# A change to a kernel

A Trainium2 kernel in raw Bass. Each change is traced through the code before it is run; then its result is given, and at the end why.

## The inputs

The reference program's inputs, by name, type and shape:

~~~text
L0_attn_x: float32 [2, 1024, 256]
L0_attn_slope_rate: float32 [16, 1, 1]
L0_attn_W_qkvu: float32 [1024, 256]
L0_attn_W_out: float32 [256, 256]
L0_ffn_wg: float32 [8, 256]
L0_ffn_sh_gate: float32 [512, 256]
L0_ffn_sh_up: float32 [512, 256]
L0_ffn_sh_down: float32 [256, 512]
L0_ffn_ex_gate: float32 [8, 512, 256]
L0_ffn_ex_up: float32 [8, 512, 256]
L0_ffn_ex_down: float32 [8, 256, 512]
L0_c: float32 [2, 256]
L0_wmod: float32 [256, 1536]
~~~

## The kernel

This version passes the check below. Parts that the changes do not touch are left out, as marked.

~~~python
import numpy as np
from contextlib import ExitStack
import concourse.bass as bass
from concourse import mybir
P = 128
B, S, D = 2, 1024, 256
KD = D // P
NH, DH = 16, 16
HP = P // DH
NT = B * S // P
NC = S // P
NE, FF, NSH = 8, 512, 8
KF = FF // P
TOP = 2
PIECE = KD * FF
NPIECE = 3
SLOT = 2 * NPIECE * PIECE
SHARED_AT = NE * SLOT + 4 * NH * P
NG = TOP * NT + NE - 1
ROW = 2 * D + 4
ACC = B * S + P
LN_EPS, RMS_EPS = 1e-5, 1e-6
QSTRIDE = 4
XPOOL = 3
RT_PICKED, RT_DONE = 17, 35
def build(nc, t):
    f32, bf16, i32, u32 = mybir.dt.float32, mybir.dt.bfloat16, mybir.dt.int32, mybir.dt.uint32
    ALU, ACT, AX = mybir.AluOpType, mybir.ActivationFunctionType, mybir.AxisListType
    ctx = ExitStack()
    with ctx:
        def sb(name, shape, dt=f32):
            return ctx.enter_context(nc.sbuf_tensor(name, shape, dt))
        def sem(name):
            return ctx.enter_context(nc.semaphore(name))
# ... lines 35 to 37 left out
        def in_att(n):
            at[0] += n
            return att[:, at[0] - n:at[0]]
        qT = in_att(KD * B * S).rearrange("p (k n) -> p k n", k=KD)
        uT = in_att(KD * B * S).rearrange("p (k n) -> p k n", k=KD)
# ... lines 43 to 76 left out
        tmp = sb("tmp", [P, 11 * 2 * D + D + ROW - 2 * D])
        used = [0]
        def carve(n, dt=f32):
            words = n if dt == f32 else n // 2
            used[0] += words
            return tmp[:, used[0] - words:used[0]] if dt == f32 else tmp[:, used[0] - words:used[0]].bitcast(dt)
        def two(n=D):
            return carve(2 * n).rearrange("p (a n) -> p a n", a=2)
        def two_t():
            return carve(2 * D).rearrange("p (a k n) -> p a k n", a=2, k=KD)
        xn = two()
        carve(ROW - 2 * D)
# ... lines 89 to 102 left out
        def stage(x, q):
            if isinstance(x, int):
                at_ = (x + 1) * SLOT + 2 * q * PIECE
                return wx[:, at_:at_ + 2 * PIECE].bitcast(f32)
            return wx[:].bitcast(f32)[:, bass.ds((x + 1) * (SLOT // 2) + q * PIECE, PIECE)]
        early_stage = qT.rearrange("p k n -> p (k n)")
        rt = wqkvu[:].rearrange("p k n -> p (k n)")
        rused = [0]
        def route(n, dt=f32):
            rused[0] += n
            a = rt[:, rused[0] - n:rused[0]]
            return a if dt == f32 else a.bitcast(dt)
        def route3(dt=f32):
            return route(NT * NE, dt).rearrange("p (t e) -> p t e", t=NT)
        lm, ex, pr, eq, pick, m1, m2, pr2, pos = (route3() for _ in range(9))
        gbw = [rt[:, i * D:(i + 1) * D] for i in range(2)]
# ... lines 119 to 125 left out
        slot_f = route(NG)
        slot_of = sb("slot_of", [1, NG], i32)
        wrow = sb("wrow", [P, B, NG])
        zer = sb("zer", [P, 2])
        dst_i = sb("dst_i", [P, NG], u32)
        ustrict = sb("ustrict", [P, P], bf16)
        onesb = sb("onesb", [P, P], bf16)
        rev = sb("rev", [P, NE])
        tok1 = sb("tok1", [P, NT])
        dummy = sb("spare", [P, 1])
        jt = sb("jt", [1, NG])
        cbc = h2s[:].rearrange("p t d -> p (t d)").bitcast(f32)[:, KD * 6 * D:KD * (6 * D + B * P)].rearrange(
            "p (k b n) -> p k b n", k=KD, b=B)
        wout = h2s[:].rearrange("p t d -> p (t d)").bitcast(f32)[:, KD * (6 * D + B * P):KD * (7 * D + B * P)].rearrange(
            "p (k n) -> p k n", k=KD)
        def diag_ap(t_, k):
            flat = t_.rearrange("p h n -> p (h n)")
            n0 = k * HP * P
            part = flat[:, n0:n0 + HP * P]
            return bass.AP(part.tensor, part.offset, [part.ap[0], [P + DH, HP], [1, DH]])
        ps = ctx.enter_context(nc.psum_tensor("ps", [P, 8, 512], f32))
        tabs = h2T.rearrange("p a k n -> p (a k n)")
        lag, causal, posn = tabs[:, 0:P], tabs[:, P:2 * P], tabs[:, 2 * P:3 * P + 1]
        early = sd.rearrange("p j h n -> p (j h n)").rearrange("p (a b c n) -> p a b c n", a=2, b=B, c=2)
        sgn, mag = early[:, 0], early[:, 1]
        def half(bank, at, n=P):
            return ps[:, bank, at:at + n]
        names = ("x w c mod z0 z1 lz v0 a0 v1 a1 v2 p2 v3 mc mr vm va st mv sdv rs nm xn tp he "
                 "qkp kh qkr qe ue "
                 "vp vr vb kp kd qd s sdm sg oe u umm kvv in_ sq y a r0 r x1 bs mv2 sd2 rc2 nm2 xn2 ha h h2 hi lo "
                 "tb hte lg le out cc ccb ge "
                 "cva cvd cvp fill ws wh wl rt rex rp sc1 sc2 mt2 "
                 "xt xe g u2 sl hh hi2 lo2 ht he2 yd ye acc gw gy meta0").split()
        s = {n: sem("s_" + n) for n in names}
        s_xg = [sem(f"s_xg{i}") for i in range(2)]
        s_st = [sem(f"s_st{i}") for i in range(2)]
        s_ld = [sem(f"s_ld{q}") for q in range(NPIECE)]
        s_qb = [sem(f"s_qb{i}") for i in range(2)]
        block = ctx.enter_context(nc.Block())
        def late(c, b, k):
            if k == 1:
                c, b = (c - 1, 1) if b == 0 else (c, 0)
            elif k == 2:
                c = c - 1
            if isinstance(c, int) and not (0 <= c < NC):
                return None
            return 2 * c + b, c + NC * b, b
        def steps(eng, step, ahead=None):
            for c in range(2):
                for b in range(2):
                    step(c, b)
            with eng.Fori(2, NC) as c:
                for b in range(2):
                    step(c, b)
            step(NC, 0)
            if ahead:
                ahead()
            step(NC, 1)
        def wait(eng, name, value):
            if not isinstance(value, int) or value > 0:
                eng.wait_ge(s[name] if isinstance(name, str) else name, value)
        def loop(eng, count, body):
            body(0)
            with eng.Fori(1, count) as i:
                body(i)
        def cols(tile):
            return bass.ts(tile, P)
        NF = NT + NG
        LO, MID, HI = 6, NT - 2, NT + 4
        LAST = HI + (NF - HI - 2) // 2 * 2
        def attention_over(e):
            e.wait_ge(s["le"], NT)
            e.wait_ge(s["lo"], NT)
            e.wait_ge(s["kvv"], KD * NT)
        def pipeline(eng, step, between=None, begin=-1):
            for f in range(-1, LO):
                if f >= begin:
                    step(f, f % 2)
                if between:
                    between(f)
            with eng.Fori(LO, MID, 2) as f:
                for j in range(2):
                    step(f + j, j, False)
            for f in range(MID, HI):
                step(f, f % 2)
            with eng.Fori(HI, LAST, 2) as f:
                for j in range(2):
                    step(f + j, j, True)
            for f in range(LAST, NF + 3):
                step(f, f % 2)
        def tile_at(f, k, p, routed):
            if isinstance(f, int):
                g = f - k
                return (g, g % 2, g >= NT) if 0 <= g < NF else None
            return f - k, (p - k) % 2, routed
        def inner_free(e, g, routed):
            if routed and not (isinstance(g, int) and g < NT + 2):
                wait(e, "ht", g - NT - 1)
            else:
                wait(e, "yd", g - 1)
        def place(g, p):
            c = (g - p) // 2
            return c + NC * p
        def weights(part, low):
            return low * NPIECE * PIECE + part * PIECE
        @block.sync
        def _(e):
            xin = t["x"].rearrange("(t p) d -> p t d", p=P)
            for g in range(4):
                e.dma_start(xres[:, 4 * g:4 * g + 4, :], xin[:, 4 * g:4 * g + 4, :]).then_inc(s["x"], 16)
            for q in range(NPIECE):
                e.dma_start(early_stage[:, q * PIECE:(q + 1) * PIECE], t["wexp"][NSH, :, q, :]).then_inc(s["ws"], 16)
            e.wait_ge(s["z0"], 2)
            zeros = qbd[0].rearrange("p k h n -> p (k h n)").bitcast(u32)
            rows = t["xg"].rearrange("(j p) d -> p j d", p=P)
            per = KD * HP * P * 2 // ROW
            nfill = 0
            for j in range(0, NG, per):
                m = min(per, NG - j)
                e.dma_start(rows[:, j:j + m, :], zeros[:, 0:m * ROW // 2].rearrange("p (j d) -> p j d", j=m)).then_inc(s["fill"], 16)
                nfill += 16
            e.dma_start(t["acc"][B * S:ACC, :], zeros[:, 0:D].bitcast(f32)).then_inc(s["fill"], 16)
            e.wait_ge(s["fill"], nfill + 16)
            def step(c, b):
                me = late(c, b, 0)
                if me is None:
                    return
                n, tile, _ = me
                if isinstance(c, int) and n == 0:
                    e.wait_ge(s["qe"], 2 * KD * NT // QSTRIDE)
                    e.wait_ge(s["z0"], 2)
                wait(e, "sg", 4 * n - 4)
                for h in range(HP):
                    rows = slice(h * DH, (h + 1) * DH)
                    e.dma_start(qbd[b][rows, :, h, :], qT[rows, :, cols(tile)]).then_inc(s_qb[b], 16)
            steps(e, step)
            def load_expert(x):
                for q in range(NPIECE):
                    if x:
                        e.wait_ge(s_ld[q], 16 * x)
                    e.dma_start(stage(x, q), t["wexp"][x, :, q, :]).then_inc(s_ld[q], 16)
            def load_rows(g, p, routed):
                if routed:
                    row = g - NT if isinstance(g, int) else e.snap(g - NT)
                    if isinstance(g, int) and g < NT + 2:
                        e.wait_ge(s["xe"], g - 1)
                    else:
                        wait(e, "meta0", g - 2 - NT + 1)
                    e.dma_start(xg[p].bitcast(u32).unsqueeze(1),
                                t["xg"].rearrange("(j p) d -> p j d", p=P)[:, bass.ds(row, 1), :]).then_inc(s_xg[p], 16)
                else:
                    if isinstance(g, int) and g < 2:
                        e.wait_ge(s["lo"], g + 1)
                        e.wait_ge(s["tp"], NT)
                    wait(e, "xe", g - 1)
                    e.dma_start(xg[p][:, 0:2 * D].unsqueeze(1), h2s[:, bass.ds(place(g, p), 1), 0:2 * D]).then_inc(s_xg[p], 16)
            def store_shared(g, p):
                wait(e, "ye", g + 1)
                e.dma_start(t["acc"][0:B * S, :].rearrange("(t p) d -> p t d", p=P)[:, bass.ds(place(g, p), 1), :],
                            yb[p].unsqueeze(1)).then_inc(s_st[p], 16)
            load_rows(0, 0, False)
            load_rows(1, 1, False)
            e.wait_ge(s["kh"], NT)
            e.wait_ge(s["qd"], NT)
            e.wait_ge(s["y"], NT)
            e.wait_ge(s["sg"], 4 * NT)
            load_expert(0)
            load_expert(1)
            e.wait_ge(s["lo"], NT)
            for x in range(NE):
                for g in range(2 * x + 2, 2 * x + 4):
                    if g < NT:
                        load_rows(g, g % 2, False)
                for g in range(2 * x - 4, 2 * x - 2):
                    if g >= 0:
                        store_shared(g, g % 2)
                if x + 2 < NE:
                    load_expert(x + 2)
            e.wait_ge(s["sc1"], 16 * NT)
            e.wait_ge(s["sc2"], 16 * NT)
            for g, done in ((0, 4), (1, 3), (2, None), (3, 2), (4, 1), (5, None)):
                load_rows(NT + g, g % 2, True)
                if done:
                    store_shared(NT - done, done % 2)
            end = NF - (NF - NT) % 2
            with e.Fori(NT + 6, end, 2) as g:
                for j in range(2):
                    load_rows(g + j, j, True)
            for g in range(end, NF):
                load_rows(g, g % 2, True)
            e.wait_ge(s["acc"], 16 * NG)
            for i in range(2):
                half_rows = slice(i * S, (i + 1) * S)
                e.dma_start(t["out"][half_rows, :], t["acc"][half_rows, :]).then_inc(s["out"], 16)
            e.wait_ge(s["out"], 32)
        @block.gpsimd
        def _(e):
            for b in range(2):
                e.memset(qbd[b], 0.0).then_inc(s["z0"], 1)
            for b in range(2):
                e.memset(vbd[b], 0.0).then_inc(s["z1"], 1)
            e.memset(kv, 0.0).then_inc(s["z1"], 1)
            for q in range(NPIECE):
                e.wait_ge(s["wh"], q + 1)
                at_ = SHARED_AT
                e.tensor_tensor(wx[:, at_ + weights(q, 1):at_ + weights(q, 1) + PIECE],
                                early_stage[:, q * PIECE:(q + 1) * PIECE],
                                wx[:, at_ + weights(q, 0):at_ + weights(q, 0) + PIECE], ALU.subtract).then_inc(s["wl"], 1)
            def step(c, b):
                if (me := late(c, b, 0)) is not None:
                    n, tile, _ = me
                    if isinstance(c, int) and n == 0:
                        e.wait_ge(s["qe"], 2 * KD * NT // QSTRIDE)
                        e.wait_ge(s["ue"], KD * NT // QSTRIDE)
                        e.wait_ge(s["p2"], 1)
                    wait(e, "sg", 4 * n - 4)
                    e.tensor_copy(kh[b], khT[:, :, cols(tile)]).then_inc(s["kh"], 1)
                    e.tensor_tensor(qdec[:, b], qT[:, :, cols(tile)], dq[:, :, :], ALU.mult).then_inc(s["qd"], 1)
                if (me := late(c, b, 1)) is not None:
                    n, tile, p = me
                    wait(e, "oe", n + 1)
                    if isinstance(c, int) and n == 0:
                        e.wait_ge(s["ue"], KD * NT // QSTRIDE)
                    wait(e, "a", n - 1)
                    e.tensor_tensor(yT[:, p], oT[:, p], uT[:, :, cols(tile)], ALU.mult).then_inc(s["y"], 1)
                if (me := late(c, b, 2)) is not None:
                    n, tile, p = me
                    wait(e, "xn2", n + 1)
                    e.tensor_tensor(xn2[:, p], xn2[:, p], modr[:, p, 2], ALU.mult).then_inc(s["ha"], 1)
                    wait(e, "ha", n + 1)
                    wait(e, "tb", n - 1)
                    wait(e, "hi", n - 1)
                    e.tensor_tensor(h2[:, p], xn2[:, p], modr[:, p, 1], ALU.add).then_inc(s["h2"], 1)
                    wait(e, "hi", n + 1)
                    wait(e, "h2", n + 1)
                    e.tensor_tensor(h2s[:, bass.ds(tile, 1), D:2 * D], h2[:, p:p + 1, :],
                                    h2s[:, bass.ds(tile, 1), 0:D], ALU.subtract).then_inc(s["lo"], 1)
            steps(e, step)
            attention_over(e)
            e.memset(dst_i[:], 0)
            def split_low(x):
                q = NPIECE - 1
                e.wait_ge(s["cva"], NPIECE * (x + 1))
                wait(e, "cvp", x)
                at_ = x * SLOT
                e.tensor_tensor(wx[:, at_ + weights(q, 1):at_ + weights(q, 1) + PIECE], stage(x, q),
                                wx[:, at_ + weights(q, 0):at_ + weights(q, 0) + PIECE], ALU.subtract).then_inc(s["cvp"], 1)
            def dispatch(which, tiles):
                for n in tiles:
                    e.indirect_dma_start(t["xg"], bass.IndirectOffsetOnAxis(ap=(idx1, idx2)[which][:, n:n + 1], axis=0),
                                         h2s[:, n, :].bitcast(u32), None).then_inc(s[("sc1", "sc2")[which]], 16)
# ... lines 377 to 394 left out
        def _(e):
# ... lines 396 to 399 left out
            NCONST = 144
# ... lines 401 to 481 left out
            def split_high(x, q):
                wait(e, "cvd", NPIECE * x)
                e.wait_ge(s_ld[q], 16 * x + 16)
                e.activation(wx[:, bass.ds(x * SLOT + weights(q, 0), PIECE)], stage(x, q), ACT.Copy).then_inc(s["cva"], 1)
            def step(f, p, routed=None):
                if (y := tile_at(f, 2, p, routed)) and y[2]:
                    g, q, _ = y
                    wait(e, "ht", g - NT + 1)
                    if not isinstance(g, int) or g >= NT + 2:
                        wait(e, "yd", g - 1)
                    e.activation(hsT[q], ps[:, 5, :].bitcast(bf16), ACT.Copy).then_inc(s["he2"], 1)
                if (y := tile_at(f, 2, p, routed)) and y[2]:
                    g, q, _ = y
                    wait(e, "meta0", g - NT + 1)
                    if not isinstance(g, int) or g >= NT + 2:
                        wait(e, "ye", g - 1)
                    e.activation(gbw[q].unsqueeze(1), modr[:, 0, 3:4, :], ACT.Copy,
                                 scale=wrow[:, 0, bass.ds(g - NT, 1)]).then_inc(s["gw"], 1)
                if (y := tile_at(f, 0, p, routed)):
                    g, q, _ = y
                    shared = not y[2]
                    wait(e, "g", g + 1)
                    wait(e, "hh", g - 1)
                    e.activation(sg[q], ps[:, 1 + 2 * q, :], ACT.Silu).then_inc(s["sl"], 1)
                    if shared and q == 1:
                        split_high((g - 1) // 2, 2)
                    elif shared and not (isinstance(g, int) and g == 0):
                        split_high(g // 2, 0)
                    wait(e, "hh", g + 1)
                    inner_free(e, g, y[2])
                    if isinstance(g, int) and g == 0:
                        e.wait_ge(s["a"], NT)
                    e.activation(hs[q][:, 0:FF], hf[q], ACT.Copy).then_inc(s["hi2"], 1)
                    if shared and q == 0 and not (isinstance(g, int) and g == 0):
                        split_high(g // 2, 1)
            def ahead():
                e.wait_ge(s["u"], NT)
                e.wait_ge(s["in_"], NT)
                step(-1, 1)
                step(0, 0)
            def extra(f):
                if f == -1:
                    e.wait_ge(s["rt"], 2)
                    e.activation(ex, lm, ACT.Exp).then_inc(s["rex"], 1)
                if f == 0:
                    split_high(0, 0)
                    split_high(0, 1)
            steps(e, step_attention, ahead)
            pipeline(e, step, extra, begin=1)
        @block.vector
        def _(e):
# ... lines 533 to 559 left out
            def normalise(i):
                for j in range(2):
                    n = 2 * i + j
                    wait(e, "tp", n - 1)
                    e.tensor_scalar(xn[:, j:j + 1, :], xres[:, bass.ds(n, 1), :], rs1[:, 1, bass.ds(n, 1)],
                                    rs1[:, 2, bass.ds(n, 1)], ALU.mult, ALU.add).then_inc(s["xn"], 1)
# ... lines 566 to 596 left out
            def scores(n, j):
                wait(e, "s", 4 * n + j + 1)
                wait(e, "sg", 4 * n + j - 3)
                e.tensor_tensor(sd[:, j], ps[:, 2 + j % 2, :].rearrange("p (h n) -> p h n", h=4),
                                decay[:, 4 * j:4 * j + 4, :], ALU.mult).then_inc(s["sdm"], 1)
# ... lines 602 to 642 left out
                        e.scalar_tensor_tensor(out=kv[:, p, k, :], in0=kv[:, p, k, :], scalar=bdec[:, k:k + 1],
                                               in1=um[:, k, :], op0=ALU.mult, op1=ALU.add).then_inc(s["kvv"], 1)
                if pr is not None:
                    wait(e, "nm2", m + 1)
                    wait(e, "h2", m - 1)
                    e.tensor_scalar(xn2[:, q:q + 1, :], xres[:, bass.ds(mt, 1), :], rs2[:, q, 3:4], rs2[:, q, 4:5],
                                    ALU.mult, ALU.add).then_inc(s["xn2"], 1)
            count = [0]
            def link(ins):
                ins.then_inc(s["rt"], 1)
                count[0] += 1
                e.wait_ge(s["rt"], count[0])
            def over(a):
                return a.unsqueeze(2).to_broadcast([P, NT, NE])
            def routing():
                revb = rev[:, :].unsqueeze(1).to_broadcast([P, NT, NE])
                yield link(e.tensor_reduce(mx, logit[:], AX.X, ALU.max))
                yield link(e.tensor_tensor(lm, logit[:], over(mx), ALU.subtract))
                e.wait_ge(s["rex"], 1)
                yield link(e.tensor_reduce(sm, ex, AX.X, ALU.add))
                yield link(e.reciprocal(rsm, sm))
                yield link(e.tensor_tensor(pr, ex, over(rsm), ALU.mult))
                def first_largest(probs, largest, mark, onehot):
                    yield link(e.tensor_reduce(largest, probs, AX.X, ALU.max))
                    yield link(e.tensor_tensor(eq, probs, over(largest), ALU.is_equal))
                    yield link(e.tensor_tensor(pick, eq, revb, ALU.mult))
                    yield link(e.tensor_reduce(mark, pick, AX.X, ALU.max))
                    yield link(e.tensor_tensor(onehot, revb, over(mark), ALU.is_equal))
                yield from first_largest(pr, p1, f1, m1)
                yield link(e.scalar_tensor_tensor(out=pr2, in0=m1, scalar=-2.0, in1=pr, op0=ALU.mult, op1=ALU.add))
                yield from first_largest(pr2, p2, f2, m2)
                yield link(e.tensor_tensor(picked, m1.rearrange("p t e -> p (t e)"), m2.rearrange("p t e -> p (t e)"), ALU.add))
                yield link(e.tensor_tensor(den, p1, p2, ALU.add))
                yield link(e.reciprocal(rden, den))
                meta = h2s[:, :, 2 * D:ROW].bitcast(f32)
                e.tensor_tensor(meta[:, :, 0], p1, rden, ALU.mult)
                e.tensor_copy(meta[:, :, 1], tok1[:])
                e.tensor_tensor(pool_w2[:, :, 0], p2, rden, ALU.mult)
                yield link(e.tensor_copy(pool_w2[:, :, 1], tok1[:]))
                e.wait_ge(s["rp"], 1)
                yield link(e.tensor_scalar(tiles_i, half(5, NT * NE, NE), float(P - 1), None, ALU.add))
                yield link(e.tensor_scalar(tiles_s, tiles_i, 7, None, ALU.arith_shift_right))
                yield link(e.tensor_copy(tiles_f, tiles_s))
                yield link(e.tensor_tensor_scan(tiles_end, ones[:, 0:NE], tiles_f, 0.0, ALU.mult, ALU.add))
                yield link(e.tensor_tensor(base, tiles_end, tiles_f, ALU.subtract))
                yield link(e.tensor_scalar(base, base, float(P), None, ALU.mult))
                yield link(e.tensor_tensor(pos, half(5, 0, NT * NE).rearrange("p (t e) -> p t e", t=NT),
                                     base.unsqueeze(1).to_broadcast([P, NT, NE]), ALU.add))
                yield link(e.tensor_tensor(eq, pos, m1, ALU.mult))
                e.tensor_reduce(mx, eq, AX.X, ALU.add)
                yield link(e.tensor_tensor(pick, pos, m2, ALU.mult))
                yield link(e.tensor_reduce(sm, pick, AX.X, ALU.add))
                e.tensor_copy(idx1, mx)
                yield link(e.tensor_copy(idx2, sm))
                yield link(e.tensor_tensor(gej[0:1], jt[:, :].unsqueeze(2).to_broadcast([1, NG, NE]),
                                     tiles_end[0:1].unsqueeze(1).to_broadcast([1, NG, NE]), ALU.is_ge))
                yield link(e.tensor_reduce(slot_f[0:1], gej[0:1], AX.X, ALU.add))
                yield link(e.tensor_scalar(slot_f[0:1], slot_f[0:1], float(NE - 1), float(SLOT), ALU.min, ALU.mult))
                yield link(e.tensor_copy(slot_of[:], slot_f[0:1]))
                assert count[0] == RT_DONE, count[0]
            def split_low(x, q):
                wait(e, "cvd", NPIECE * x)
                e.wait_ge(s["cva"], NPIECE * x + q + 1)
                if q == 1:
                    wait(e, "cvp", min(x, XPOOL) if isinstance(x, int) else XPOOL)
                e.tensor_tensor(wx[:, bass.ds(x * SLOT + weights(q, 1), PIECE)], stage(x, q),
                                wx[:, bass.ds(x * SLOT + weights(q, 0), PIECE)], ALU.subtract).then_inc(
                                    s["cvd"], 2 if q == 1 and isinstance(x, int) and x < XPOOL else 1)
            def step(f, p, routed=None):
                if (y := tile_at(f, -1, p, routed)):
                    g, q, _ = y
                    wait(e, "xt", g + 1)
                    wait(e, "u2", g - 1)
                    e.tensor_copy(xT[q].bitcast(u32), ps[:, 0, 0:D].bitcast(u32)).then_inc(s["xe"], 1)
                if (y := tile_at(f, -1, p, routed)) and y[2]:
                    g, q, _ = y
                    m = xg[q][:, 2 * D:ROW].bitcast(f32)
                    j = bass.ds(g - NT, 1)
                    wait(e, s_xg[q], 8 * (g - q) + 16)
                    wait(e, "meta0", g - NT)
                    e.tensor_scalar(zer[:, 0:1], m[:, 1:2], 0.0, dummy[:, 0:1], ALU.is_equal, ALU.mult).then_inc(s["ge"], 1)
                    e.tensor_scalar(wrow[:, 1, j], m[:, 1:2], float(S), m[:, 0:1], ALU.is_gt, ALU.mult).then_inc(s["ge"], 1)
                    wait(e, "ge", 2 * (g - NT + 1))
                    e.tensor_tensor(wrow[:, 0, j], m[:, 0:1], wrow[:, 1, j], ALU.subtract)
                    e.scalar_tensor_tensor(out=dst_i[:, j], in0=m[:, 1:2], scalar=-1.0, in1=zer[:, 0:1],
                                           op0=ALU.add, op1=ALU.add).then_inc(s["meta0"], 1)
                if (y := tile_at(f, 1, p, routed)):
                    g, q, _ = y
                    wait(e, "hi2", g + 1)
                    e.tensor_tensor(hs[q][:, FF:2 * FF], hf[q], hs[q][:, 0:FF], ALU.subtract).then_inc(s["lo2"], 1)
                if (y := tile_at(f, 0, p, routed)):
                    g, q, _ = y
                    shared = not y[2]
                    if shared and q == 1:
                        split_low((g - 1) // 2, 1)
                    wait(e, "u2", g + 1)
                    wait(e, "sl", g + 1)
                    e.tensor_tensor(hf[q], ps[:, 2 + 2 * q, :], sg[q], ALU.mult).then_inc(s["hh"], 1)
                    if shared and q == 0 and not (isinstance(g, int) and g == 0):
                        split_low(g // 2, 0)
                    if shared and q == 1 and not (isinstance(g, int) and g < 2 * XPOOL):
                        split_low((g - 1) // 2, 2)
                if (y := tile_at(f, 3, p, routed)):
                    g, q, _ = y
                    if y[2]:
                        r = g - NT
                        wait(e, "gw", r + 1)
                        e.scalar_tensor_tensor(out=gbw[q].unsqueeze(1), in0=modr[:, 1, 3:4, :], scalar=wrow[:, 1, bass.ds(r, 1)],
                                               in1=gbw[q].unsqueeze(1), op0=ALU.mult, op1=ALU.add).then_inc(s["gy"], 1)
                        wait(e, "yd", g + 1)
                        wait(e, "gy", g + 1)
                        if isinstance(g, int) and g < NT + 2:
                            e.wait_ge(s_st[q], 16 * NT // 2)
                        else:
                            wait(e, "acc", 16 * (g - 2 - NT + 1))
                        e.tensor_tensor(yb[q], ps[:, 6 + q, 0:D], gbw[q], ALU.mult).then_inc(s["ye"], 1)
                    else:
                        wait(e, s_st[q], 8 * (g - q))
                        wait(e, "yd", g + 1)
                        if isinstance(g, int) and g == 0:
                            e.wait_ge(s["h2"], NT)
                        e.tensor_tensor(yb[q], ps[:, 6 + q, 0:D], modr[:, q, 3, :], ALU.mult).then_inc(s["gy"], 1)
                        wait(e, "gy", g + 1)
                        e.tensor_tensor(yb[q].unsqueeze(1), yb[q].unsqueeze(1), xres[:, bass.ds(place(g, q), 1), :],
                                        ALU.add).then_inc(s["ye"], 1)
            def ahead():
                e.wait_ge(s["u"], NT)
                e.wait_ge(s["in_"], NT)
                e.wait_ge(s["kvv"], KD * NT)
                step(-1, 1)
                step(0, 0)
            steps(e, step_attention, ahead)
            attention_over(e)
            e.wait_ge(s["cc"], 64)
            todo = routing()
            share = {-1: 8, 0: 9, 1: 6, 2: 6, 3: 6, 4: 2, 5: 2}
            def extra(f):
                for _ in range(share[f]):
                    next(todo, None)
                if f == 0:
                    split_low(0, 0)
            pipeline(e, step, extra, begin=1)
            assert not list(todo)
        @block.tensor
        def _(e):
            e.wait_ge(s["mod"], 16)
            e.wait_ge(s["a0"], 1)
            for a in range(2):
                for k in range(KD):
                    for kk in range(KD):
                        ins = e.matmul(half(6, (a * KD + k) * B, B), wmod[:, kk, (a * KD + k) * P:(a * KD + k + 1) * P],
                                       cs[:, kk, :], start=kk == 0, stop=kk == KD - 1)
            ins.then_inc(s["mr"], 1)
            e.wait_ge(s["ccb"], 1)
            for b in range(B):
                for a in range(2):
                    for kk in range(KD):
                        ins = e.matmul(ps[:, 2 + 2 * b + a, :], cbc[:, kk, b, :],
                                       wmod[:, kk, 2 * D + 512 * a:2 * D + 512 * (a + 1)], start=kk == 0, stop=kk == KD - 1)
            ins.then_inc(s["mr"], 1)
            def turn(i):
                for j in range(2):
                    n = 2 * i + j
                    e.wait_ge(s["xn"], n + 1)
                    wait(e, "he", n - 1)
                    for k in range(KD):
                        ins = e.transpose(half(j, k * P), xn[:, j, k * P:(k + 1) * P], ident[:])
                    ins.then_inc(s["tp"], 1)
            loop(e, NT // 2, turn)
            e.wait_ge(s["w"], 48)
            e.wait_ge(s["he"], NT)
            e.wait_ge(s["vm"], 3 * B)
            def project(g):
                for j in range(3 * KD):
                    if not isinstance(g, int):
                        if j < 2 * KD:
                            e.wait_ge(s["qe"], 2 * KD * g - 2 * KD + j + 1)
                        else:
                            e.wait_ge(s["ue"], KD * g - KD + (j - 2 * KD) + 1)
                    col = j * P if j < 2 * KD else 3 * D + (j - 2 * KD) * P
                    for kk in range(KD):
                        ins = e.matmul(ps[:, j, :], wqkvu[:, kk, col:col + P], hT[:, kk, bass.ts(g, QSTRIDE * P)],
                                       start=kk == 0, stop=kk == KD - 1)
                    ins.then_inc(s["qkp"], 1)
            loop(e, NT // QSTRIDE, project)
            e.wait_ge(s["qe"], 2 * KD * NT // QSTRIDE)
            e.wait_ge(s["ue"], KD * NT // QSTRIDE)
            e.wait_ge(s["v3"], B)
            def qk(n, tile, p, j):
                wait(e, "sdm", 4 * n + j - 1)
                if j == 0:
                    wait(e, s_qb[p], 16 * HP * (tile - NC * p + 1))
                k = j // 2
                e.matmul(ps[:, 2 + j % 2, :], kh[p][:, k, :],
                         qbd[p][:, k, 4 * (j % 2):4 * (j % 2) + 4, :].rearrange("p h n -> p (h n)"),
                         start=True, stop=True).then_inc(s["s"], 1)
            def inter(n, p, k):
                if k == 0:
                    wait(e, "oe", n)
                    wait(e, "qd", n + 1)
                    wait(e, "kvv", KD * (n - 1))
                ins = e.matmul(half(5, k * P), kv[:, p, k, :], qdec[:, p, k, :], start=True, stop=False)
                if k == 1:
                    ins.then_inc(s["in_"], 1)
            def values(n, p, j):
                wait(e, "sdm", 4 * n + j + 1)
                k = j // 2
                for h in range(4):
                    ins = e.matmul(half(5, k * P), vbd[p][:, 4 * j + h, :], sd[:, j, h, :],
                                   start=False, stop=j % 2 == 1 and h == 3)
                ins.then_inc(s["sg"], 1)
            def step_attention(c, b):
# ... lines 855 to 897 left out
                        ins = e.matmul(half(6, k * P), kdec[:, p, k * P:(k + 1) * P], vtok[:, p, k * P:(k + 1) * P],
                                       start=True, stop=True)
                    ins.then_inc(s["u"], 1)
                    inter(n, p, 1)
                    values(n, p, 2)
                    values(n, p, 3)
                if pp is not None:
                    wait(e, "hte", m2 + 1)
                    for k in range(KD):
                        ins = e.matmul(half(4, D), h2T[:, q2, k, :], wg[:, k, :], start=k == 0, stop=k == KD - 1)
                    ins.then_inc(s["lg"], 1)
            def turn_rows(g, p, routed):
                wait(e, s_xg[p], 8 * (g - p) + 16)
                wait(e, "xe", g)
                for m in range(4):
                    ins = e.transpose(ps[:, 0, 0:D].bitcast(bf16)[:, m * P:(m + 1) * P], xg[p][:, m * P:(m + 1) * P], identb[:])
                ins.then_inc(s["xt"], 1)
            def slot(g, routed):
                if not routed:
                    return SHARED_AT
                return e.value_load(slot_of[0:1, bass.ds(g - NT, 1)], min_val=0, max_val=(NE - 1) * SLOT)
            PASSES = ((0, 0), (0, 1), (1, 0))
            def gate_up(g, p, routed):
                at_ = slot(g, routed)
                wait(e, "xe", g + 1)
                for part, name, free in ((0, "g", "sl"), (1, "u2", "hh")):
                    wait(e, free, g - 1)
                    n = 0
                    if not routed:
                        for m in range(KF):
                            for n in range(3 * KD):
                                k, (a, w) = n // 3, PASSES[n % 3]
                                off = at_ + weights(part, w) + k * FF + m * P
                                ins = e.matmul(half(1 + 2 * p + part, m * P), wx[:, off:off + P],
                                               xT[p][:, (2 * a + k) * P:(2 * a + k + 1) * P],
                                               start=n == 0, stop=n == 3 * KD - 1)
                        ins.then_inc(s[name], 1)
                        continue
                    for k in range(KD):
                        for a, w in PASSES:
                            ins = e.matmul(ps[:, 1 + 2 * p + part, :], xT[p][:, (2 * a + k) * P:(2 * a + k + 1) * P],
                                           wx[:, bass.ds(at_ + weights(part, w) + k * FF, FF)],
                                           start=n == 0, stop=n == 3 * KD - 1)
                            n += 1
                    ins.then_inc(s[name], 1)
            def turn_inner(g, p):
                wait(e, "lo2", g + 1)
                wait(e, "he2", g - NT)
                for m in range(2 * KF):
                    ins = e.transpose(ps[:, 5, :].bitcast(bf16)[:, m * P:(m + 1) * P], hs[p][:, m * P:(m + 1) * P], identb[:])
                ins.then_inc(s["ht"], 1)
            def down(g, p, routed):
                at_ = slot(g, routed)
                inner = hsT[p] if routed else hs[p]
                if routed:
                    wait(e, "he2", g - NT + 1)
                else:
                    wait(e, "lo2", g + 1)
                wait(e, "ye", g - 1)
                n = 0
                for k in range(KF):
                    for a, w in PASSES:
                        ins = e.matmul(ps[:, 6 + p, 0:D], inner[:, (KF * a + k) * P:(KF * a + k + 1) * P],
                                       wx[:, bass.ds(at_ + weights(2, w) + k * D, D)],
                                       start=n == 0, stop=n == 3 * KF - 1)
                        n += 1
                ins.then_inc(s["yd"], 1)
            def step(f, p, routed=None):
                late_rows = isinstance(f, int) and f == NT - 1
                if (y := tile_at(f, -1, p, routed)) and not late_rows:
                    turn_rows(*y)
                if (y := tile_at(f, 0, p, routed)):
                    if isinstance(f, int) and f == NT:
                        e.wait_ge(s["cvd"], NPIECE * NE)
                        e.wait_ge(s["cvp"], XPOOL)
                        e.wait_ge(s["rt"], RT_DONE)
                    gate_up(*y)
                if (y := tile_at(f, 2, p, routed)):
                    down(*y)
                if (y := tile_at(f, 1, p, routed)) and y[2]:
                    turn_inner(y[0], y[1])
                if late_rows:
                    turn_rows(NT, NT % 2, True)
            def rank(f):
                if f != 1:
                    return
                e.wait_ge(s["rt"], RT_PICKED)
                e.matmul(half(5, 0, NT * NE), ustrict[:], picked, start=True, stop=False, skip_group_check=True)
                for k in range(1, NT):
                    e.matmul(half(5, k * NE, (NT - k) * NE), onesb[:], picked[:, 0:(NT - k) * NE],
                             start=False, stop=False, skip_group_check=True)
                for k in range(NT):
                    ins = e.matmul(half(5, NT * NE, NE), onesb[:], picked[:, k * NE:(k + 1) * NE],
                                   start=False, stop=k == NT - 1, skip_group_check=True)
                ins.then_inc(s["rp"], 1)
            def ahead():
                e.wait_ge(s["vr"], 3 * NT)
                e.wait_ge(s["kd"], NT)
                e.wait_ge(s["sdm"], 4 * NT)
                step(-1, 1)
                step(0, 0)
            steps(e, step_attention, ahead)
            attention_over(e)
            e.wait_ge(s["x1"], NT)
            pipeline(e, step, rank, begin=1)
def constants():
    f = np.float32
    m = np.arange(P)
    same = (m[:, None] // DH == m[None, :] // DH).astype(f)
    return dict(
        lag=np.maximum(m[None, :] - m[:, None], 0).astype(f),
        causal=(m[None, :] >= m[:, None]).astype(f),
        posn=np.concatenate([np.tile(m + 1, (P, 1)), (P - 1 - m)[:, None]], 1).astype(f),
        headm=np.stack([same] * KD, 1),
        ident=np.eye(P, dtype=f),
        ones=np.ones((P, P), f),
        rev=np.tile(NE - np.arange(NE), (P, 1)).astype(f),
        tok1=(np.arange(NT)[None, :] * P + m[:, None] + 1).astype(f),
        dummy=(B * S + 1 + m)[:, None].astype(f),
        jt=np.arange(NG)[None, :].astype(f),
    )
def layout(i):
    def rows(w):
        return np.ascontiguousarray(w.reshape(-1, P, w.shape[-1]).transpose(1, 0, 2))
    slope = i["L0_attn_slope_rate"].reshape(NH)
    a = dict(
        x=i["L0_attn_x"].reshape(B * S, D),
        cT=rows(i["L0_c"].T),
        slr=np.ascontiguousarray(np.broadcast_to(slope, (P, NH))),
        slc=np.ascontiguousarray(np.repeat(slope, DH).reshape(KD, P).T),
        wmod=rows(i["L0_wmod"]),
        wqkvu=rows(i["L0_attn_W_qkvu"].T),
        wout=rows(i["L0_attn_W_out"].T),
    )
    a["wg"] = np.zeros((P, KD, P), np.float32)
    a["wg"][:, :, 0:NE] = rows(i["L0_ffn_wg"].T)
    gate = [*i["L0_ffn_ex_gate"], i["L0_ffn_sh_gate"]]
    up = [*i["L0_ffn_ex_up"], i["L0_ffn_sh_up"]]
    down = [*i["L0_ffn_ex_down"], i["L0_ffn_sh_down"]]
    a["wexp"] = np.stack([np.stack([rows(w.T).reshape(P, PIECE) for w in three], 1)
                          for three in zip(gate, up, down)])
    a.update(constants())
    return a
def kernel(**inputs):
    import concourse.bacc as bacc
    from concourse.bass_utils import run_bass_kernel_spmd
    nc = bacc.Bacc("TRN2", target_bir_lowering=False, num_devices=1)
    arrays = layout({k: np.asarray(v) for k, v in inputs.items()})
    t = {n: nc.dram_tensor("in_" + n, a.shape, mybir.dt.from_np(a.dtype), kind="ExternalInput").ap()
         for n, a in arrays.items()}
    t["xg"] = nc.dram_tensor("dispatched", [NG * P, ROW // 2], mybir.dt.uint32).ap()
    t["acc"] = nc.dram_tensor("expert_sum", [ACC, D], mybir.dt.float32).ap()
    t["out"] = nc.dram_tensor("out", [B * S, D], mybir.dt.float32, kind="ExternalOutput").ap()
    build(nc, t)
    r = run_bass_kernel_spmd(nc, [{"in_" + n: a for n, a in arrays.items()}], core_ids=[0])
    return r.results[0]["out"].reshape(B, S, D)
~~~

## The check

Each version is built for the chip and then run in the instruction-level simulator with its race detector on. The run must end, and the outputs must be finite and agree with the reference within bounds. A version can fail by a data race, a semaphore race, a deadlock, NaN or inf, wrong values, a read of memory that it has not written, or a refusal by the build. The simulator fills memory that was never written with NaN and refuses most reads of bytes that still belong to an earlier tile.

## Change 1, to the kernel above

~~~diff
--- before.py
+++ after.py
@@ -191,7 +191,7 @@
         def cols(tile):
             return bass.ts(tile, P)
         NF = NT + NG
-        LO, MID, HI = 6, NT - 2, NT + 4
+        LO, MID, HI = 6, NT - 2, NT + 6
         LAST = HI + (NF - HI - 2) // 2 * 2
         def attention_over(e):
             e.wait_ge(s["le"], NT)
@@ -218,6 +218,8 @@
                 g = f - k
                 return (g, g % 2, g >= NT) if 0 <= g < NF else None
             return f - k, (p - k) % 2, routed
+        def late_rows(f):
+            return isinstance(f, int) and f == NT - 1
         def inner_free(e, g, routed):
             if routed and not (isinstance(g, int) and g < NT + 2):
                 wait(e, "ht", g - NT - 1)
@@ -303,7 +305,7 @@
                     load_expert(x + 2)
             e.wait_ge(s["sc1"], 16 * NT)
             e.wait_ge(s["sc2"], 16 * NT)
-            for g, done in ((0, 4), (1, 3), (2, None), (3, 2), (4, 1), (5, None)):
+            for g, done in ((0, None), (1, None), (2, 4), (3, 3), (4, 2), (5, 1)):
                 load_rows(NT + g, g % 2, True)
                 if done:
                     store_shared(NT - done, done % 2)
@@ -708,7 +710,7 @@
                 e.tensor_tensor(wx[:, bass.ds(x * SLOT + weights(q, 1), PIECE)], stage(x, q),
                                 wx[:, bass.ds(x * SLOT + weights(q, 0), PIECE)], ALU.subtract).then_inc(
                                     s["cvd"], 2 if q == 1 and isinstance(x, int) and x < XPOOL else 1)
-            def step(f, p, routed=None):
+            def take_rows(f, p, routed):
                 if (y := tile_at(f, -1, p, routed)):
                     g, q, _ = y
                     wait(e, "xt", g + 1)
@@ -726,6 +728,9 @@
                     e.tensor_tensor(wrow[:, 0, j], m[:, 0:1], wrow[:, 1, j], ALU.subtract)
                     e.scalar_tensor_tensor(out=dst_i[:, j], in0=m[:, 1:2], scalar=-1.0, in1=zer[:, 0:1],
                                            op0=ALU.add, op1=ALU.add).then_inc(s["meta0"], 1)
+            def step(f, p, routed=None):
+                if not late_rows(f):
+                    take_rows(f, p, routed)
                 if (y := tile_at(f, 1, p, routed)):
                     g, q, _ = y
                     wait(e, "hi2", g + 1)
@@ -765,6 +770,8 @@
                         wait(e, "gy", g + 1)
                         e.tensor_tensor(yb[q].unsqueeze(1), yb[q].unsqueeze(1), xres[:, bass.ds(place(g, q), 1), :],
                                         ALU.add).then_inc(s["ye"], 1)
+                if late_rows(f):
+                    take_rows(f, p, routed)
             def ahead():
                 e.wait_ge(s["u"], NT)
                 e.wait_ge(s["in_"], NT)
@@ -963,8 +970,7 @@
                         n += 1
                 ins.then_inc(s["yd"], 1)
             def step(f, p, routed=None):
-                late_rows = isinstance(f, int) and f == NT - 1
-                if (y := tile_at(f, -1, p, routed)) and not late_rows:
+                if (y := tile_at(f, -1, p, routed)) and not late_rows(f):
                     turn_rows(*y)
                 if (y := tile_at(f, 0, p, routed)):
                     if isinstance(f, int) and f == NT:
@@ -976,7 +982,7 @@
                     down(*y)
                 if (y := tile_at(f, 1, p, routed)) and y[2]:
                     turn_inner(y[0], y[1])
-                if late_rows:
+                if late_rows(f):
                     turn_rows(NT, NT % 2, True)
             def rank(f):
                 if f != 1:
~~~

### Trace

**Step 1. The diff, hunk by hunk.** Constants: P = 128, NT = 16, NG = 2·16 + 7 = 39, NF = 55.
- Hunk 1: `HI` goes from 20 to 22. This changes `pipeline` on scalar, vector and tensor.
- Hunk 2: adds a function `late_rows(f)`, true only for the int f = 15.
- Hunk 3: on sync, shared stores 12 to 15 move later among the row loads 16 to 21. It touches `yb`, `t["acc"]`, `xg`, `s_st`, `s_xg`, and waits on `meta0` and `ye`.
- Hunks 4 to 6: on vector, the two k = -1 blocks become `take_rows`, run first in `step` except at f = 15, where it runs last. They touch bank 0, `xT`, `wrow`, `zer`, `dst_i`, `xe`, `ge`, `meta0`.
- Hunks 7 and 8: on tensor, the local boolean `late_rows` becomes a call.

**Step 2. Loop bounds.** `LAST = HI + (NF - HI - 2) // 2 * 2` was 20 + 32 = 52 and is now 22 + 30 = 52. Python steps cover f = 14 to 21, the `Fori` covers 22 to 51, and the tail covers 52 to 57. No step is lost or repeated. The start 22 is even, so j equals the parity of f, and `(p - k) % 2` agrees with `g % 2`. At f = 22 the oldest tile is k = 3, g = 19, which is routed, so `routed=True` is right for all of k = -1 to 3.

**Step 3. What the int form changes at f = 20 and 21.** Branches that ask `isinstance(g, int) and g < NT + 2` are the ones to test.
- Scalar: k = 2 gives g = 18 and 19, k = 0 gives g = 20 and 21. All are at least 18, so the same waits are emitted as in the loop form.
- Tensor: `slot` does `value_load(slot_of[0:1, bass.ds(g - NT, 1)])` with int offsets, as it already does for g = 16 to 19.
- Vector, k = 3: f = 20 gives g = 17, which now takes `e.wait_ge(s_st[q], 16 * NT // 2)`, that is `s_st[1]` ≥ 128. In the loop form it waited `acc` ≥ 16·(17 − 18 + 1) = 0. f = 21 gives g = 18 and waits `acc` ≥ 16.

So the one real difference is a stronger wait at g = 17. It can harm by deadlock, which step 5 tests.

**Step 4. Names and Python scoping.** `late_rows` is defined in `build` before the block functions. In the tensor `step` the assignment is gone and both uses are calls, so the name resolves to the outer function. With a register f it returns False and `take_rows` or `turn_rows` runs first. `take_rows(f, p, routed)` gets all three arguments and uses `e`, `s_xg`, `wrow`, `zer`, `dst_i`, `dummy`, `xT`, all in scope.

**Step 5. Does the new store order deadlock?** Sync issues in this order: load 16 (`xe` ≥ 15), load 17 (`xe` ≥ 16), load 18 (`meta0` ≥ 1), store 12 (`ye` ≥ 13), load 19 (`meta0` ≥ 2), store 13 (`ye` ≥ 14), load 20 (`meta0` ≥ 3), store 14 (`ye` ≥ 15), load 21 (`meta0` ≥ 4), store 15 (`ye` ≥ 16), load 22 (`meta0` ≥ 5). Stores 0 to 11 precede, in the loop over x up to 7.

Vector, by step:
- f = 15: k = 3, g = 12 waits `s_st[0]` ≥ 96, six even stores up to 10, already issued. It makes `ye` 13. Then rows 16: `s_xg[0]` ≥ 144, eight shared loads plus load 16. `meta0` becomes 1.
- f = 16: rows 17 need load 17, which needs `xe` = 16 from f = 14. `meta0` = 2. g = 13 waits `s_st[1]` ≥ 96, odd stores to 11. `ye` = 14.
- f = 17: rows 18 need `s_xg[0]` ≥ 160, load 18, released by `meta0` 1. g = 14 waits `s_st[0]` ≥ 112, store 12, released by `ye` 13. `ye` = 15, `meta0` = 3.
- f = 18: rows 19 need load 19, released by `meta0` 2 from f = 16. g = 15 waits `s_st[1]` ≥ 112, store 13, released by `ye` 14. `ye` = 16, `meta0` = 4.
- f = 19: rows 20 need load 20 (`meta0` 3, from f = 17). g = 16 waits `s_st[0]` ≥ 128, store 14, released by `ye` 15. `meta0` = 5.
- f = 20: rows 21 need load 21 (`meta0` 4). g = 17 waits `s_st[1]` ≥ 128, store 15, released by `ye` 16 from f = 18.
- f = 21: rows 22 need load 22 (`meta0` 5, from f = 19). g = 18 waits `acc` ≥ 16.

Every wait is met by an earlier vector step. The chain has no cycle.

**Step 6. Rows 16 last at f = 15 on vector.** Does tensor or scalar need `xe` = 17 before vector finishes f = 15? Tensor at f = 15 runs `gate_up(15)` (`xe` ≥ 16, `sl` and `hh` ≥ 14), `down(13)` (`lo2` ≥ 14, `ye` ≥ 12), then `turn_rows(16)` with `xe` ≥ 16. None needs 17. Vector's g = 15 product needs `u2` and `sl` ≥ 16, from `gate_up(15)` and scalar; g = 12 needs `yd` ≥ 13, from tensor f = 14. After that `xt` ≥ 17 comes from the late `turn_rows(16)`. At f = 16 tensor's `turn_rows(17)` waits `xe` ≥ 17, the end of vector f = 15. Closed without a cycle.

Vector thus no longer sits on `xt` 17 before doing the work of f = 15; only the place of the wait moved.

**Step 7. Data at the moved rows.** Bank 0: the copy of tile 16 waits `xt` ≥ 17, and the next write to it waits `xe` ≥ 17, so the Trainium skill's PSUM rule on two engines in one bank is kept. `xT[0]`: the `u2` ≥ 15 wait covers tile 14's matmuls, its last readers. `zer`, `ge` and `meta0` still go in the order 16, 17, 18, with `ge` ≥ 2 then 4. `xg[0]` is reloaded by load 18 only after `meta0` 1, which follows the copy and metadata reads of tile 16.

**Step 8. Does anything overwrite `yb` before a later store reads it?** Writers of `yb[0]` after g = 12: g = 14 (waits 112, store 12 landed), g = 16 (128, store 14 landed), g = 18 (`acc` ≥ 16). Writers of `yb[1]` after g = 13: g = 15 (112, store 13), g = 17 (128, store 15), then `acc`. The g = 17 case is the sharp one: the Trainium skill on DMA says one queue gives no completion order, so arrival of rows 21 would prove nothing about a store. The explicit wait, reached because 17 is now an int, closes it.

Is any of these counts ambiguous? Store 14 needs `ye` 15, produced after the 112 wait, so `s_st[0]` cannot reach 112 through another DMA. The same holds for store 15 and `s_st[1]`. No mixed increments.

**Step 9. DRAM `acc`.** Routed scatter-adds must follow all shared stores. The gpsimd scatter lines are left out. In the earlier order, too, no printed wait put store 15 before `ye` 17, so its guard lies in those lines. If it is a wait on both `s_st`, no cycle forms: store 15 depends on vector f = 18 only, while `acc` is first needed at f = 21.

**Step 10. Weighing.** No fault found in any hunk. The riskiest new access is the write of `yb[1]` for g = 17 against the delayed store of tile 15; `e.wait_ge(s_st[q], 16 * NT // 2)`, now reached because `HI` is 22, closes it. The unseen scatter lines leave a small doubt. The forecast is that the version passes.

Verdict before the run: it passes the check (chance of passing: 89 in 100).

### Result

The version passed the check.

## Why change 1 passed

A near version failed with a data race:

~~~text
RaceCondition: Single-core race (core 0)
WRITE(tmp) without proper synchronization with prior op READ(tmp) that updates s_st1 to 128, but this WRITE only waited on s_st1 >= 112. The prior op is SDMA packets on HWDGE queue of SP (qSPDynamicHW) engines 0,1,2,3,4,5,6,7,8,9,10,11,12,13,14,15 (#203 on engine 0).
Prior Instruction I-368 :  SP DMACopy wait:S[s_ye]>=16 out=[dt.float32@expert_sum_set+491520:[[256, 128], [1, 256]]] in=[dt.float32@tmp_set+4356:[[5892, 128], [1, 256]]] queue=qSPDynamicHW mode=Copy oob_is_err=True cce_op=AluOpType.bypass single_packet=False ant_dge_precooked=True  update:S[s_st1]+=16
[cut]
~~~

From that version to this one:

~~~diff
--- before.py
+++ after.py
@@ -192,5 +192,5 @@
             return bass.ts(tile, P)
         NF = NT + NG
-        LO, MID, HI = 6, NT - 2, NT + 4
+        LO, MID, HI = 6, NT - 2, NT + 6
         LAST = HI + (NF - HI - 2) // 2 * 2
         def attention_over(e):
~~~

The easiest place to break is `yb[1]`. Hunk 3 moves store 15 (`ye` ≥ 16) from before load 21 to after it, while vector at f = 20 overwrites `yb[1]` for g = 17.

With `HI` = 22, f = 20 is a Python int, so g = 17 passes `g < NT + 2` and emits `e.wait_ge(s_st[q], 16 * NT // 2)`: `s_st[1]` ≥ 128, eight odd stores including store 15.

The near version differs only in `HI` = 20. There g is a register and the else branch waits `acc` ≥ 16·(17 − 18 + 1) = 0. Its message shows a `tmp` write that had waited only for `s_st1` ≥ 112 (g = 15's wait), against I-368, an SP store waiting `s_ye` ≥ 16 and raising `s_st1` to 128: store 15. The cut message does not print the writer, likely g = 17's `yb` product.

The kernel before the change also had `HI` = 20. There load 21 followed store 15, and f = 20 waits `s_xg[1]` ≥ 176 before writing. The DMA page says a later descriptor's completion on one engine's queue implies the earlier one finished reading.

The rule, from code and message: a vector overwrite of a buffer that an SP store reads must come behind a wait for that store, on its own semaphore or on that of a later DMA on its queue whose completion shows that the store has finished reading.

The trace in hindsight. The forecast was right. Steps 3 and 8 decided it: the int form at f = 20 brings the `s_st[1]` ≥ 128 wait.

Step 8 errs in "arrival of rows 21 would prove nothing about a store". The DMA page denies order for writes but says an earlier descriptor has finished reading. Rows 21 prove nothing about store 15 here because load 21 is now issued before it; in the kernel before the change they did protect it.

Step 9 rested on the left-out scatter lines; the pass settles its doubt for the simulator, not for a chip. The counts in steps 2, 5 and 7 recount correctly.

To carry over. When DMA stores are moved behind loads on a queue, check whether a later load's completion was what protected the stored buffer, and whether the next writer, in its int or its register form, waits on the store's own semaphore.
